# A change to a kernel

A Trainium2 kernel in Tile for eight cores. Each change is traced through the code before it is run; then its result is given, and at the end why.

## The inputs

From the reference program:

~~~python
kernel_name = 'mk_adaln_d2_jaxref_r8_0219d5'
~~~

The reference program's inputs, by name, type and shape, before any split over the cores:

~~~text
L0_attn_x: bfloat16 [8, 512, 128]
L0_attn_norm1_g: bfloat16 [128]
L0_attn_norm1_b: bfloat16 [128]
L0_attn_qkv_w: bfloat16 [384, 128]
L0_attn_proj_w: bfloat16 [128, 128]
L0_attn_proj_b: bfloat16 [128]
L0_attn_norm2_g: bfloat16 [128]
L0_attn_norm2_b: bfloat16 [128]
L0_attn_fc1_w: bfloat16 [512, 128]
L0_attn_fc1_b: bfloat16 [512]
L0_attn_fc2_w: bfloat16 [128, 512]
L0_attn_fc2_b: bfloat16 [128]
L0_ffn_Wg: bfloat16 [8, 128, 512]
L0_ffn_Wu: bfloat16 [8, 128, 512]
L0_ffn_Wd: bfloat16 [8, 512, 128]
L0_c: bfloat16 [8, 128]
L0_wmod: bfloat16 [128, 768]
L1_attn_Wqkv: bfloat16 [128, 384]
L1_attn_Wout: bfloat16 [128, 128]
L1_attn_head_scales: bfloat16 [8]
L1_attn_head_dirs: bfloat16 [8, 3]
L1_ffn_Wq: bfloat16 [16, 64, 128]
L1_ffn_Wk: bfloat16 [16, 64, 128]
L1_ffn_Wv: bfloat16 [8, 64, 128]
L1_ffn_Ws: bfloat16 [16, 8, 128]
L1_ffn_Wd: bfloat16 [16, 8, 128]
L1_ffn_Wo: bfloat16 [8, 128, 64]
L1_c: bfloat16 [8, 128]
L1_wmod: bfloat16 [128, 768]
~~~

## The kernel

This version passes the check below. Parts that the changes do not touch are left out, as marked.

~~~python
import concourse.bass as bass
import concourse.tile as tile
from concourse import mybir
dt = mybir.dt
AF = mybir.ActivationFunctionType
OP = mybir.AluOpType
AX = mybir.AxisListType
# ... lines 8 to 32 stand in the diff
            if nbig[0] % 3 == 0:
                return ps.tile(shape, dtype, name="u", tag="u", bufs=1)
            return ps.tile(shape, dtype, name="big", tag="big", bufs=2)
        def big2(shape, dtype=F32):
# ... lines 37 to 66 stand in the diff
        nc.sync.dma_start(out=aout[:], in_=ins["L1_attn_Wout"][:, :])
        hsb = S([8, 1], BF, "hsb")
        nc.sync.dma_start(out=hsb[:], in_=ins["L1_attn_head_scales"].rearrange("(a b) -> a b", b=1))
# ... lines 70 to 80 stand in the diff
        fo = S([128, 8, 64], BF, "fo")
        nc.sync.dma_start(out=fo[:], in_=ins["L1_ffn_Wo"].rearrange("e f d -> f e d"))
        moe_cm = tc.tile_pool(name="moe", bufs=1)
        moe = moe_cm.__enter__()
        Wg, Wu, Wd = [], [], []
        for e in range(8):
            g = moe.tile([128, 512], F32R, name=f"Wg{e}")
            nc.gpsimd.dma_start(out=g[:], in_=ins["L0_ffn_Wg"][e])
            u = moe.tile([128, 512], F32R, name=f"Wu{e}")
            nc.gpsimd.dma_start(out=u[:], in_=ins["L0_ffn_Wu"][e])
# ... lines 91 to 118 stand in the diff
        nc.gpsimd.affine_select(out=nm_q[:], in_=zer[:], pattern=[[-1, 128]], compare_op=OP.is_ge, fill=-1e30, base=0, channel_multiplier=1)
        nm_k = S([128, 128], BF, "nm_k")
        nc.gpsimd.affine_select(out=nm_k[:], in_=zer[:], pattern=[[1, 128]], compare_op=OP.is_ge, fill=-1e30, base=0, channel_multiplier=-1)
        sel_t = []
        for places in (((0, 16), (33, 49)), ((16, 32),), ((0, 16), (16, 32)), ((33, 49),)):
            t = S([128, 4, 2, 64], BF, "selm")
            nc.gpsimd.memset(t[:], 0.0)
            for a, b in places:
                nc.gpsimd.tensor_copy(t[:, :, :, a:b], eye_f[:].rearrange("p (c g d) -> p c g d", c=4, g=2))
# ... lines 128 to 141 stand in the diff
        scf = S([128, 2], F32, "scf")
        nc.vector.tensor_mul(scf[:], sr[:], vec[:, 10:12])
# ... lines 144 to 302 stand in the diff
        nc.vector.tensor_scalar(fog[:], fo[:], col(1, 5), None, OP.mult)
        foT = S([128, 4, 128], BF, "foT")
        tr(foT, [fog[:, 2 * i : 2 * i + 2, :].rearrange("p e d -> p (e d)") for i in range(4)])
        dirf = S([8, 3], F32, "dirf")
        nc.vector.tensor_copy(dirf[:], dirb[:])
        hsf = S([8, 1], F32, "hsf")
        nc.vector.tensor_copy(hsf[:], hsb[:])
        D = S([8, 8, 16], F32, "D")
        nc.gpsimd.memset(D[:], 0.0)
# ... lines 312 to 348 stand in the diff
        va = L([128, 4, 8, 17], dt.float16, "va")
        nc.gpsimd.memset(va[:, :, :, 16:17], 1.0)
        nc.scalar.copy(va[:, :, :, 0:16], vp[:].rearrange("p j (h d) -> p j h d", d=16))
        qst, kst = [], []
        for c in range(4):
            t = big([128, 2, 512])
            mm(t[:, 0, :], QH[:, c].rearrange("p g r -> p (g r)"), q_hi[:], start=True, stop=False)
            mm(t[:, 0, :], QL[:, c].rearrange("p g r -> p (g r)"), q_lo[:], start=False, stop=True)
            mm(t[:, 1, :], KH[:, c].rearrange("p g r -> p (g r)"), k_hi[:], start=True, stop=False)
            mm(t[:, 1, :], KL[:, c].rearrange("p g r -> p (g r)"), k_lo[:], start=False, stop=True)
            q = L([128, 512], BF, f"qst{c}")
            nc.scalar.copy(q[:], t[:, 0, :])
            k = L([128, 512], BF, f"kst{c}")
            nc.vector.tensor_scalar(k[:], t[:, 1, :], onerow[:], None, OP.add)
            qst.append(q), kst.append(k)
# ... lines 364 to 393 stand in the diff
                        mm(sp[:, g, o : o + N], k[HALF[g], kc * 128 : kc * 128 + 128], qm[HALF[g], kc * 128 : 512], start=True, stop=False, skip_group_check=True)
                    for g in range(2):
# ... lines 396 to 401 stand in the diff
                    for kc in range(qi + 1):
# ... lines 403 to 430 stand in the diff
            m1 = LR([128, 64], F32, "m1")
            nc.vector.reduce_max(m1[:], gv, AX.X)
            ism = LR([128, 64, 8], F32, "ism", bufs=1)
            nc.vector.tensor_tensor(ism[:], gv, m1[:].unsqueeze(2).to_broadcast([128, 64, 8]), OP.is_ge)
            gm2 = LR([128, 64, 8], F32, "gm2", bufs=1)
            nc.vector.scalar_tensor_tensor(gm2[:], ism[:], -1e30, gv, OP.mult, OP.add)
            m2 = LR([128, 64], F32, "m2")
            nc.vector.reduce_max(m2[:], gm2[:], AX.X)
            nc.vector.tensor_tensor(dst, gv, m2[:].unsqueeze(2).to_broadcast([128, 64, 8]), OP.is_ge)
            return gp
        selv = L([128, 64, 8], BF, "selv")
        gp = top2(0, selv[:])
        sg_ = L([128, 4, 128], F32, "sg_")
        nc.vector.tensor_scalar(sg_[:], gp[:], -80.0, None, OP.max)
        nc.scalar.activation(sg_[:], sg_[:], AF.Exp, scale=-1.0)
        nc.scalar.activation(sg_[:], sg_[:], AF.Ln, bias=eps[:, 2:3])
        nc.scalar.activation(sg_[:], sg_[:], AF.Exp, scale=-1.0)
        mix = L([128, 4, 16, 8], BF, "mix")
        nc.vector.tensor_mul(mix[:].rearrange("p j h e -> p (j h) e"), sg_[:].rearrange("p j (h e) -> p (j h) e", e=8), selv[:])
# ... lines 450 to 459 stand in the diff
        def scores(qh, c):
            for k2 in range(2):
                sp = big2([128, 2, 2, 256])
                for kk in range(2):
                    kc = 2 * k2 + kk
                    for i in range(2):
                        mm(sp[:, i, kk, :], kTf[HALF[i], c, kc * 128 : kc * 128 + 128], qTf[HALF[i], c, qh * 256 : qh * 256 + 256], start=True, stop=True)
                pt = LR([128, 2, 2, 256], BF, name="pf", tag="pf", bufs=18)
                nc.scalar.activation(pt[:], sp[:], AF.Exp)
                PF[qh, c, k2] = pt
        def vmix(j, hh, eng):
            tm = LR([128, 8, 64, 8], BF, name="tm", bufs=3)
            eng.tensor_tensor(
                tm[:],
                mix[:, j, hh * 8 : hh * 8 + 8, :].unsqueeze(2).to_broadcast([128, 8, 64, 8]),
# ... lines 475 to 505 stand in the diff
            mo2 = LR([128, 8, 4], BF, name="mo2", bufs=4)
            nc.vector.tensor_mul(mo2[:], mo[:, j, :, 4 * c4 : 4 * c4 + 4], rlf[:, j, 4 * c4 : 4 * c4 + 4].unsqueeze(1).to_broadcast([128, 8, 4]))
            to = LR([128, 8, 64, 4], BF, name="to", bufs=3)
            eng.tensor_tensor(
# ... lines 510 to 512 left out
                OP.mult,
# ... lines 514 to 526 left out
        for qh in range(2):
            u = ps.tile([128, 2, 4, 128], F32, name="u", tag="u", bufs=1)
            js = slice(2 * qh, 2 * qh + 2)
            for c4 in range(4):
                an = LR([128, 2, 64, 4], BF, name="an", bufs=3)
                for c in (2 * c4, 2 * c4 + 1):
                    av = p1([128, 2, 2, 65])
                    for i in range(2):
                        for qi in range(2):
                            for kc in range(4):
                                mm(av[:, i, qi, :], PF[qh, c, kc // 2][:, i, kc % 2, qi * 128 : qi * 128 + 128], V[:, kc, 2 * c + i, :], start=kc == 0, stop=kc == 3)
# ... lines 538 to 543 stand in the diff
                    scores(1, 2 * c4)
# ... lines 545 to 561 stand in the diff
                u = ps.tile([128, 4, 128], F32, name="u", tag="u", bufs=1)
                for c4 in range(4):
                    an = LR([128, 64, 4], BF, name="an2", tag="an", bufs=3)
                    for c in (2 * c4, 2 * c4 + 1):
                        sp = big2([128, 2, 512])
                        for i in range(2):
                            mm(sp[:, i, :], qTf[HALF[i], c, j * 128 : j * 128 + 128], kTf[HALF[i], c, :], start=True, stop=True)
                        nm = LR([128, 2], F32, name="nm")
                        nc.vector.tensor_reduce(nm[:], sp[:], AX.X, OP.max, negate=True)
# ... lines 571 to 573 left out
                        pt = big2([128, 2, 4, 128], BF)
# ... lines 575 to 586 left out
                    mix_out(u, c4 == 0, c4 == 3, an[:], j, c4, nc.vector)
                finish(u[:], j)
        every = L([128, 2, 8, 256], BF, "every")
        ov = out.rearrange("r (p j) f -> p r j f", j=4)
        with tc.collective(replica_groups=[list(range(8))], shared_outs=[every[:]], sems=2) as cc:
            incs = []
            for h in range(2):
                incs.append(cc.remote_dma_broadcast_einops(every[:, h], y[:, 2 * h : 2 * h + 2, :].rearrange("p j f -> p (j f)"), remote_sem=cc.sems[h], repeat="R p f -> S p R f"))
            for h in range(2):
# ... lines 596 to 598 stand in the diff
~~~

## The check

Each version is built for the chip and then run in the instruction-level simulator with its race detector on. The run must end, and the outputs must be finite and agree with the reference within bounds. A version can fail by a data race, a semaphore race, a deadlock, NaN or inf, wrong values, a read of memory that it has not written, or a refusal by the build. The simulator fills memory that was never written with NaN and refuses most reads of bytes that still belong to an earlier tile. Tile gives a tile its slot at its first write; tiles of one tag take their slots in the order in which the code first writes them, while other ready work may be reordered; a deadlock over slots is found when the kernel is built. The race detector takes semaphore waits and drains, with what follows from them, as order. Queue order serves between TensorE's matmuls and transposes, except in the row-tile case below; on another engine it does not order a compute instruction's write after an earlier compute instruction's read, whatever the distance. It also counts as data races, when nothing orders them, two engines on one PSUM bank and 32-partition quadrant, reads included; two matmuls from different row tiles of one tiling mode into one bank and quadrant; and two Pool instructions in which different Q7 cores both read or both write the same 16 partitions, the cores being counted from each operand's start partition. A wait on an engine's compute instruction covers its earlier compute instructions. Most reads of SBUF or PSUM bytes last written under another tensor's name are refused, padding included.

## Change 1, to the kernel above

~~~diff
--- before.py
+++ after.py
@@ -8,25 +8,29 @@
 F32, F32R, BF = dt.float32, dt.float32r, dt.bfloat16
 MESH = ("core_a", "core_b", "hbm")
 SET_EXP = "natural_log_exp_and_others"
+HALF = (slice(0, 64), slice(64, 128))
+COLS = (slice(0, 256), slice(256, 512))
 def input_shard_spec():
     return {
         "L0_attn_x": (MESH, None, None),
         "L0_c": (MESH, None),
         "L1_c": (MESH, None),
     }
-def f32(ap):
-    return ap.bitcast(F32)
 def kernel(tc, ins, outs):
     nc = tc.nc
     out = outs[0]
     PS = bass.MemoryType.PSUM
-    with tc.tile_pool(name="sb", bufs=1) as sb, tc.tile_pool(name="rot", bufs=2) as rot, tc.tile_pool(
-        name="ps", bufs=1, space=PS
-    ) as ps:
+    with tc.tile_pool(name="sb", bufs=1) as sb, tc.tile_pool(name="rot", bufs=2) as rot:
         cnt = [0]
+        ps_cm = tc.tile_pool(name="ps0", bufs=1, space=PS)
+        ps = ps_cm.__enter__()
         def S(shape, dtype=BF, name=None):
             cnt[0] += 1
             return sb.tile(shape, dtype, name=f"{name or 't'}_{cnt[0]}")
+        def b1(shape, dtype=F32):
+            return ps.tile(shape, dtype, name="b1", tag="b1", bufs=6)
+        def w1(shape, dtype=F32):
+            return ps.tile(shape, dtype, name="w1", tag="w1", bufs=2)
         nbig = [0]
         def big(shape, dtype=F32):
             nbig[0] += 1
@@ -37,30 +41,46 @@
             return ps.tile(shape, dtype, name="big", tag="big", bufs=2)
         def p1(shape, dtype=F32):
             return ps.tile(shape, dtype, name="p1", tag="p1", bufs=2)
-        p2 = p1
         mm = nc.tensor.matmul
+        nc.scalar.preload_act_table_set(SET_EXP)
+        ones_f = S([128, 128], F32, "ones_f")
+        nc.gpsimd.memset(ones_f[:], 1.0)
+        eye_f = S([128, 128], F32, "eye_f")
+        nc.gpsimd.affine_select(out=eye_f[:], in_=ones_f[:], pattern=[[-1, 128]], compare_op=OP.is_equal, fill=0.0, base=0, channel_multiplier=1)
+        eye = S([128, 128], BF, "eye")
+        nc.vector.tensor_copy(eye[:], eye_f[:])
+        mean_r = S([128, 128], F32R, "mean_r")
+        nc.vector.tensor_scalar(mean_r[:], ones_f[:], 1.0 / 128, None, OP.mult)
+        cen_r = S([128, 128], F32, "cen_r")
+        nc.vector.tensor_scalar(cen_r[:], eye_f[:], -1.0 / 128, None, OP.add)
+        eps = S([128, 3], F32, "eps")
+        nc.vector.memset(eps[:, 0:1], 1e-5)
+        nc.vector.memset(eps[:, 1:2], 1e-6)
+        nc.vector.memset(eps[:, 2:3], 1.0)
+        bd0 = S([128, 16, 8], F32, "bd0")
+        nc.gpsimd.affine_select(out=bd0[:], in_=ones_f[:].rearrange("p (g d) -> p g d", d=8), pattern=[[-8, 16], [0, 8]], compare_op=OP.is_ge, fill=0.0, base=0, channel_multiplier=1)
+        bd = S([128, 16, 8], F32, "bd")
+        nc.gpsimd.affine_select(out=bd[:], in_=bd0[:], pattern=[[8, 16], [0, 8]], compare_op=OP.is_ge, fill=0.0, base=7, channel_multiplier=-1)
+        bdf = bd[:].rearrange("p g d -> p (g d)")
         x_tok = S([128, 4, 128], BF, "x_tok")
-        nc.sync.dma_start(out=x_tok[:], in_=ins["L0_attn_x"][0].rearrange("(j p) d -> p j d", p=128))
-        rows = S([13, 128], BF, "rows")
-        for i, (nm) in enumerate(["L0_attn_norm1_g", "L0_attn_norm1_b", "L0_attn_proj_b", "L0_attn_norm2_g", "L0_attn_norm2_b", "L0_attn_fc2_b"]):
+        nc.sync.dma_start(out=x_tok[:], in_=ins["L0_attn_x"][0].rearrange("(p j) d -> p j d", j=4))
+        rows = S([12, 128], BF, "rows")
+        nc.scalar.dma_start(out=rows[10:11, :], in_=ins["L0_c"][:, :])
+        nc.scalar.dma_start(out=rows[11:12, :], in_=ins["L1_c"][:, :])
+        wmod = [S([128, 768], BF, "wmod") for _ in range(2)]
+        nc.sync.dma_start(out=wmod[0][:], in_=ins["L0_wmod"][:, :])
+        for i, nm in enumerate(["L0_attn_norm1_g", "L0_attn_norm1_b", "L0_attn_proj_b", "L0_attn_norm2_g", "L0_attn_norm2_b", "L0_attn_fc2_b"]):
             nc.scalar.dma_start(out=rows[i : i + 1, :], in_=ins[nm].rearrange("(a b) -> a b", a=1))
         nc.scalar.dma_start(out=rows[6:10, :], in_=ins["L0_attn_fc1_b"].rearrange("(a b) -> a b", a=4))
-        nc.scalar.dma_start(out=rows[10:11, :], in_=ins["L0_c"][:, :])
-        nc.scalar.dma_start(out=rows[11:12, :], in_=ins["L1_c"][:, :])
-        nc.scalar.dma_start(out=rows[12:13, :], in_=ins["L1_c"][:, :])
-        wmod = []
-        for l in range(2):
-            w = S([128, 768], BF, "wmod")
-            nc.sync.dma_start(out=w[:], in_=ins[f"L{l}_wmod"][:, :])
-            wmod.append(w)
         qkvw = S([128, 3, 128], BF, "qkvw")
-        nc.sync.dma_start(out=qkvw[:], in_=ins["L0_attn_qkv_w"].rearrange("(k p) c -> p k c", p=128))
+        nc.sync.dma_start(out=qkvw[:], in_=ins["L0_attn_qkv_w"].rearrange("(p k) c -> p k c", k=3))
         projw = S([128, 128], BF, "projw")
         nc.sync.dma_start(out=projw[:], in_=ins["L0_attn_proj_w"][:, :])
         fc1w = S([128, 4, 128], BF, "fc1w")
-        nc.sync.dma_start(out=fc1w[:], in_=ins["L0_attn_fc1_w"].rearrange("(k p) c -> p k c", p=128))
+        nc.sync.dma_start(out=fc1w[:], in_=ins["L0_attn_fc1_w"].rearrange("(p k) c -> p k c", k=4))
         fc2w = S([128, 512], BF, "fc2w")
         nc.sync.dma_start(out=fc2w[:], in_=ins["L0_attn_fc2_w"][:, :])
+        nc.sync.dma_start(out=wmod[1][:], in_=ins["L1_wmod"][:, :])
         aqkv = S([128, 384], BF, "aqkv")
         nc.sync.dma_start(out=aqkv[:], in_=ins["L1_attn_Wqkv"][:, :])
         aout = S([128, 128], BF, "aout")
@@ -70,11 +90,11 @@
         dirb = S([8, 3], BF, "dirb")
         nc.sync.dma_start(out=dirb[:], in_=ins["L1_attn_head_dirs"][:, :])
         fq = S([128, 8, 128], BF, "fq")
-        nc.sync.dma_start(out=fq[:], in_=ins["L1_ffn_Wq"].rearrange("(k h) d c -> (h d) k c", h=2))
+        nc.sync.dma_start(out=fq[:], in_=ins["L1_ffn_Wq"].rearrange("h d c -> (h d) c").rearrange("(p k) c -> p k c", k=8))
         fk = S([128, 8, 128], BF, "fk")
-        nc.sync.dma_start(out=fk[:], in_=ins["L1_ffn_Wk"].rearrange("(k h) d c -> (h d) k c", h=2))
+        nc.sync.dma_start(out=fk[:], in_=ins["L1_ffn_Wk"].rearrange("h d c -> (h d) c").rearrange("(p k) c -> p k c", k=8))
         fv = S([128, 4, 128], BF, "fv")
-        nc.sync.dma_start(out=fv[:], in_=ins["L1_ffn_Wv"].rearrange("(k h) d c -> (h d) k c", h=2))
+        nc.sync.dma_start(out=fv[:], in_=ins["L1_ffn_Wv"].rearrange("e d c -> (e d) c").rearrange("(p k) c -> p k c", k=4))
         fs = S([128, 2, 128], BF, "fs")
         nc.sync.dma_start(out=fs[:, 0, :], in_=ins["L1_ffn_Ws"].rearrange("h e c -> (h e) c"))
         nc.sync.dma_start(out=fs[:, 1, :], in_=ins["L1_ffn_Wd"].rearrange("h e c -> (h e) c"))
@@ -91,28 +111,7 @@
             d = moe.tile([128, 4, 128], F32R, name=f"Wd{e}")
             nc.gpsimd.dma_start(out=d[:], in_=ins["L0_ffn_Wd"][e].rearrange("(k p) c -> p k c", p=128))
             Wg.append(g), Wu.append(u), Wd.append(d)
-        nc.scalar.preload_act_table_set(SET_EXP)
-        ones_f = S([128, 128], F32, "ones_f")
-        nc.gpsimd.memset(ones_f[:], 1.0)
-        eye_f = S([128, 128], F32, "eye_f")
-        nc.gpsimd.affine_select(out=eye_f[:], in_=ones_f[:], pattern=[[-1, 128]], compare_op=OP.is_equal, fill=0.0, base=0, channel_multiplier=1)
-        eye = S([128, 128], BF, "eye")
-        nc.vector.tensor_copy(eye[:], eye_f[:])
         ones_b = S([128, 128], BF, "ones_b")
-        nc.vector.tensor_copy(ones_b[:], ones_f[:])
-        mean_r = S([128, 128], F32R, "mean_r")
-        nc.vector.tensor_scalar(mean_r[:], ones_f[:], 1.0 / 128, None, OP.mult)
-        cen_r = S([128, 128], F32, "cen_r")
-        nc.vector.tensor_scalar(cen_r[:], eye_f[:], -1.0 / 128, None, OP.add)
-        eps = S([128, 3], F32, "eps")
-        nc.vector.memset(eps[:, 2:3], 1.0)
-        nc.vector.memset(eps[:, 0:1], 1e-5)
-        nc.vector.memset(eps[:, 1:2], 1e-6)
-        bd0 = S([128, 16, 8], F32, "bd0")
-        nc.gpsimd.affine_select(out=bd0[:], in_=ones_f[:].rearrange("p (g d) -> p g d", d=8), pattern=[[-8, 16], [0, 8]], compare_op=OP.is_ge, fill=0.0, base=0, channel_multiplier=1)
-        bd = S([128, 16, 8], F32, "bd")
-        nc.gpsimd.affine_select(out=bd[:], in_=bd0[:], pattern=[[8, 16], [0, 8]], compare_op=OP.is_ge, fill=0.0, base=7, channel_multiplier=-1)
-        bdf = bd[:].rearrange("p g d -> p (g d)")
         zer = S([128, 128], F32, "zer")
         nc.gpsimd.memset(zer[:], 0.0)
         nm_q = S([128, 128], BF, "nm_q")
@@ -128,14 +127,21 @@
             sel_t.append(t)
         QH, QL, KH, KL = sel_t
         onerow = S([128, 1], F32, "onerow")
-        nc.vector.tensor_add(onerow[:], eye_f[:, 32:33], eye_f[:, 96:97])
-        vps = p1([128, 13], BF)
-        nc.tensor.transpose(vps[:], rows[:], eye[:13, :13])
-        vec = S([128, 13], F32, "vec")
+        nc.gpsimd.tensor_add(onerow[:], eye_f[:, 32:33], eye_f[:, 96:97])
+        x0 = moe.tile([128, 512], F32, name="x0")
+        for h in range(2):
+            xps = b1([128, 2, 128], BF)
+            for i in range(2):
+                nc.tensor.transpose(xps[:, i, :], x_tok[:, 2 * h + i, :], eye[:])
+            nc.vector.tensor_copy(x0[:, COLS[h]], xps[:].rearrange("p a b -> p (a b)"))
+        vps = w1([128, 12], BF)
+        nc.tensor.transpose(vps[:], rows[:], eye[:12, :12])
+        vec = S([128, 12], F32, "vec")
         nc.vector.tensor_copy(vec[:], vps[:])
-        g1, b1, pb, g2, b2, f2b = (vec[:, i : i + 1] for i in range(6))
+        g1, b_1, pb, g2, b_2, f2b = (vec[:, i : i + 1] for i in range(6))
         sc = S([128, 2], F32, "sc")
-        nc.scalar.activation(sc[:], vec[:, 10:12], AF.Exp, scale=-1.0)
+        nc.vector.tensor_scalar(sc[:], vec[:, 10:12], -80.0, None, OP.max)
+        nc.scalar.activation(sc[:], sc[:], AF.Exp, scale=-1.0)
         nc.vector.tensor_scalar(sc[:], sc[:], 1.0, None, OP.add)
         sr = S([128, 2], F32, "sr")
         nc.vector.reciprocal(sr[:], sc[:])
@@ -144,159 +150,173 @@
         scb = S([128, 2, 2], BF, "scb")
         nc.vector.tensor_copy(scb[:, :, 0], scf[:])
         nc.vector.tensor_sub(scb[:, :, 1], scf[:], scb[:, :, 0])
-        mps = p1([128, 2, 6, 2])
+        mods = []
         for l in range(2):
+            mps = w1([128, 6, 2])
             for j in range(6):
-                mm(mps[:, l, j, :], wmod[l][:, j * 128 : (j + 1) * 128], scb[:, l, :], start=True, stop=True)
-        mod = S([128, 2, 6], F32, "mod")
-        nc.vector.tensor_reduce(mod[:], mps[:], AX.X, OP.add)
-        modp = S([128, 2, 6], F32, "modp")
-        nc.vector.tensor_scalar(modp[:], mod[:], 1.0, None, OP.add)
-        ab = S([128, 2, 6], F32, "ab")
-        nc.scalar.activation(ab[:], mod[:], AF.Abs)
-        nc.vector.tensor_scalar(ab[:], ab[:], 0.25, None, OP.max)
-        sg = S([128, 2, 6], F32, "sg")
-        nc.vector.tensor_scalar(sg[:], mod[:], 0.0, 2.0, OP.is_ge, OP.mult)
-        nc.vector.tensor_scalar(sg[:], sg[:], -1.0, None, OP.add)
-        gat = S([128, 2, 6], F32, "gat")
-        nc.vector.tensor_mul(gat[:], sg[:], ab[:])
+                mm(mps[:, j, :], wmod[l][:, j * 128 : (j + 1) * 128], scb[:, l, :], start=True, stop=True)
+            mod = S([128, 6], F32, "mod")
+            nc.vector.tensor_reduce(mod[:], mps[:], AX.X, OP.add)
+            modp = S([128, 6], F32, "modp")
+            nc.vector.tensor_scalar(modp[:], mod[:], 1.0, None, OP.add)
+            ab = S([128, 6], F32, "ab")
+            nc.vector.tensor_scalar(ab[:], mod[:], -1.0, None, OP.mult)
+            nc.vector.tensor_tensor(ab[:], ab[:], mod[:], OP.max)
+            nc.vector.tensor_scalar(ab[:], ab[:], 0.25, None, OP.max)
+            sg = S([128, 6], F32, "sg")
+            nc.vector.tensor_scalar(sg[:], mod[:], 0.0, 2.0, OP.is_ge, OP.mult)
+            gat = S([128, 6], F32, "gat")
+            nc.vector.scalar_tensor_tensor(gat[:], sg[:], -1.0, ab[:], OP.add, OP.mult)
+            mods.append((mod, modp, gat))
         def col(l, j):
-            t = {0: mod, 1: modp, 2: gat, 3: mod, 4: modp, 5: gat}[j]
-            return t[:, l, j : j + 1]
+            return mods[l][j % 3][:, j : j + 1]
         def tr(dst, srcs, evac=None):
             n = len(srcs)
             for s in range(0, n, 8):
                 m = min(8, n - s)
-                t = p2([128, m, 128], BF)
+                t = w1([128, m, 128], BF)
                 for i in range(m):
                     nc.tensor.transpose(t[:, i, :], srcs[s + i], eye[:])
                 (evac or nc.vector.tensor_copy)(dst[:, s : s + m, :], t[:])
-        qkvT = S([128, 3, 128], F32, "qkvT")
-        tr(qkvT, [qkvw[:, i, :] for i in range(3)])
+        def tr_rows(dst, src, k, scale=None):
+            t = w1([128, k, 128], BF)
+            for i in range(k):
+                nc.tensor.transpose(t[:, i, :], src[:, i, :], eye[:])
+            dv = dst.rearrange("c (p k) -> c k p", k=k)
+            if scale is None:
+                nc.vector.tensor_copy(dv, t[:])
+            else:
+                nc.vector.tensor_scalar(dv, t[:], scale, None, OP.mult)
+        qkvT = S([128, 384], F32, "qkvT")
+        tr_rows(qkvT[:], qkvw, 3)
         projT = S([128, 1, 128], F32, "projT")
         tr(projT, [projw[:]])
         fc1T = S([128, 4, 128], F32, "fc1T")
-        tr(fc1T, [fc1w[:, i, :] for i in range(4)])
+        tr_rows(fc1T[:].rearrange("c k p -> c (k p)"), fc1w, 4)
         fc2T = S([128, 4, 128], F32, "fc2T")
         tr(fc2T, [fc2w[:, i * 128 : (i + 1) * 128] for i in range(4)])
-        def layer_norm(src_r, gain, bias, out_tile, perm=False):
-            xc = p1([128, 512])
-            mm(xc[:], cen_r[:], src_r[:], start=True, stop=True)
-            sq = rot.tile([128, 512], F32R, name="sq")
-            nc.scalar.activation(sq[:], xc[:], AF.Square)
-            var = p2([128, 512])
-            mm(var[:], mean_r[:], sq[:], start=True, stop=True)
-            lv = rot.tile([128, 512], F32, name="lv")
-            nc.scalar.activation(lv[:], var[:], AF.Ln, bias=eps[:, 0:1])
-            rs = rot.tile([128, 512], F32, name="rs")
-            nc.scalar.activation(rs[:], lv[:], AF.Exp, scale=-0.5)
-            xn = rot.tile([128, 512], F32, name="xn")
-            nc.vector.tensor_mul(xn[:], xc[:], rs[:])
-            if perm:
-                nc.vector.tensor_scalar(out_tile[:].rearrange("f j p -> f p j"), xn[:].rearrange("f (p j) -> f p j", j=4), gain, bias, OP.mult, OP.add)
-            else:
-                nc.vector.tensor_scalar(out_tile[:], xn[:], gain, bias, OP.mult, OP.add)
-        xps = p1([128, 512], BF)
-        for j in range(4):
-            nc.tensor.transpose(xps[:, j * 128 : (j + 1) * 128], x_tok[:, j, :], eye[:])
-        x0 = moe.tile([128, 512], F32, name="x0")
-        nc.vector.tensor_copy(x0[:], xps[:])
+        def layer_norm(src, gain, bias, dst, bank):
+            xc, rs = [], []
+            for h in range(2):
+                t = bank([128, 256])
+                mm(t[:], cen_r[:], src[:, COLS[h]], start=True, stop=True)
+                xc.append(t)
+            var = []
+            for h in range(2):
+                sq = rot.tile([128, 256], F32R, name="sq")
+                nc.scalar.activation(sq[:], xc[h][:], AF.Square)
+                t = bank([128, 256])
+                mm(t[:], mean_r[:], sq[:], start=True, stop=True)
+                var.append(t)
+            for h in range(2):
+                lv = rot.tile([128, 256], F32, name="lv")
+                nc.scalar.activation(lv[:], var[h][:], AF.Ln, bias=eps[:, 0:1])
+                r = rot.tile([128, 256], F32, name="rs")
+                last = nc.scalar.activation(r[:], lv[:], AF.Exp, scale=-0.5)
+                rs.append(r)
+            for h in range(2):
+                xn = rot.tile([128, 256], F32, name="xn")
+                nc.vector.tensor_mul(xn[:], xc[h][:], rs[h][:])
+                o, view = dst(h)
+                nc.vector.tensor_scalar(o, view(xn[:]), gain, bias, OP.mult, OP.add)
+            return last
+        def plain(t):
+            return lambda h: (t[:, COLS[h]], lambda a: a)
+        def preload_after(inst, table):
+            with tc.issue_after(inst.ins):
+                nc.scalar.preload_act_table_set(table)
+        f2g = S([128, 1], F32, "f2g")
+        nc.vector.tensor_mul(f2g[:], f2b, col(0, 2))
+        x0b = moe.tile([128, 512], F32, name="x0b")
         h1 = moe.tile([128, 512], F32, name="h1")
-        layer_norm(x0, col(0, 1), col(0, 0), h1)
+        layer_norm(x0, col(0, 1), col(0, 0), plain(h1), b1)
         hn = moe.tile([128, 512], F32, name="hn")
-        layer_norm(h1, g1, b1, hn)
-        qps = p1([128, 512])
-        mm(qps[:], qkvT[:, 0, :], hn[:], start=True, stop=True)
-        kv = big([128, 4, 256])
-        for j in range(4):
-            mm(kv[:, j, :], hn[:, j * 128 : (j + 1) * 128], qkvT[:, 1:3, :], start=True, stop=True)
-        ek = moe.tile([128, 4, 128], F32, name="ek")
-        nc.scalar.activation(ek[:], kv[:, :, 0:128], AF.Exp)
-        nc.vector.tensor_scalar(ek[:], ek[:], 1.0, None, OP.min)
+        layer_norm(h1, g1, b_1, plain(hn), b1)
+        nc.vector.tensor_scalar(x0b[:], x0[:], f2g[:], None, OP.add)
+        q1 = moe.tile([128, 512], F32, name="q1")
         k1 = moe.tile([128, 4, 128], F32, name="k1")
-        nc.vector.scalar_tensor_tensor(k1[:], kv[:, :, 0:128], 0.0, ek[:], OP.max, OP.add)
         v1 = moe.tile([128, 4, 129], F32, name="v1")
         nc.gpsimd.memset(v1[:, :, 128:129], 1.0)
-        nc.scalar.copy(v1[:, :, 0:128], kv[:, :, 128:256])
-        eq = moe.tile([128, 512], F32, name="eq")
-        nc.scalar.activation(eq[:], qps[:], AF.Exp)
-        nc.vector.tensor_scalar(eq[:], eq[:], 1.0, None, OP.min)
-        q1 = moe.tile([128, 512], F32, name="q1")
-        nc.vector.scalar_tensor_tensor(q1[:], qps[:], 0.0, eq[:], OP.max, OP.add)
-        kvf = p2([128, 129])
+        def elu1(dst, src, name):
+            e = moe.tile([128, 256], F32, name=name, bufs=2)
+            ev = e[:].rearrange("p (a b) -> p a b", a=src.shape[1]) if len(src.shape) == 3 else e[:]
+            nc.vector.tensor_scalar(ev, src, 0.0, None, OP.min)
+            nc.scalar.activation(e[:], e[:], AF.Exp)
+            nc.vector.scalar_tensor_tensor(dst, src, 0.0, ev, OP.max, OP.add)
+        kvs, qps = [], []
+        for h in range(2):
+            kv = b1([128, 2, 256])
+            for i in range(2):
+                j = 2 * h + i
+                mm(kv[:, i, :], hn[:, j * 128 : (j + 1) * 128], qkvT[:, 128:384], start=True, stop=True)
+            kvs.append(kv)
+        for h in range(2):
+            js = slice(2 * h, 2 * h + 2)
+            elu1(k1[:, js, :], kvs[h][:, :, 0:128], "ek")
+            nc.scalar.copy(v1[:, js, 0:128], kvs[h][:, :, 128:256])
+        for h in range(2):
+            qp = b1([128, 256])
+            mm(qp[:], qkvT[:, 0:128], hn[:, COLS[h]], start=True, stop=True)
+            qps.append(qp)
+        kvf = b1([128, 129])
         for j in range(4):
             mm(kvf[:], k1[:, j, :], v1[:, j, :], start=j == 0, stop=j == 3)
+        for h in range(2):
+            elu1(q1[:, COLS[h]], qps[h][:], "eq")
         kvb = moe.tile([128, 128], F32, name="kvb")
         nc.vector.tensor_mul(kvb[:], kvf[:, 0:128], bdf)
         ksb = moe.tile([128, 128], F32, name="ksb")
         nc.vector.tensor_scalar(ksb[:], bdf, kvf[:, 128:129], None, OP.mult)
-        den = p2([128, 512])
-        mm(den[:], ksb[:], q1[:], start=True, stop=True)
-        num = p1([128, 512])
-        mm(num[:], kvb[:], q1[:], start=True, stop=True)
-        ld = rot.tile([128, 512], F32, name="lv")
-        nc.scalar.activation(ld[:], den[:], AF.Ln, bias=eps[:, 1:2])
-        rd = rot.tile([128, 512], F32, name="rs")
-        nc.scalar.activation(rd[:], ld[:], AF.Exp, scale=-1.0)
         at = moe.tile([128, 512], F32, name="at")
-        nc.vector.tensor_mul(at[:], num[:], rd[:])
-        yps = p1([128, 512])
-        mm(yps[:], projT[:, 0, :], at[:], start=True, stop=True)
         x1 = moe.tile([128, 512], F32, name="x1")
-        nc.vector.scalar_tensor_tensor(x1[:], yps[:], pb, h1[:], OP.add, OP.add)
+        x1b = moe.tile([128, 512], F32, name="x1b")
+        den, num = [], []
+        for h in range(2):
+            t = b1([128, 256])
+            mm(t[:], ksb[:], q1[:, COLS[h]], start=True, stop=True)
+            den.append(t)
+            t = b1([128, 256])
+            mm(t[:], kvb[:], q1[:, COLS[h]], start=True, stop=True)
+            num.append(t)
+        for h in range(2):
+            ld = rot.tile([128, 256], F32, name="lv")
+            nc.scalar.activation(ld[:], den[h][:], AF.Ln, bias=eps[:, 1:2])
+            rd = rot.tile([128, 256], F32, name="rs")
+            nc.scalar.activation(rd[:], ld[:], AF.Exp, scale=-1.0)
+            nc.vector.tensor_mul(at[:, COLS[h]], num[h][:], rd[:])
+        for h in range(2):
+            t = b1([128, 256])
+            mm(t[:], projT[:, 0, :], at[:, COLS[h]], start=True, stop=True)
+            nc.vector.scalar_tensor_tensor(x1[:, COLS[h]], t[:], pb, h1[:, COLS[h]], OP.add, OP.add)
         h2 = moe.tile([128, 512], F32, name="h2")
-        layer_norm(x1, g2, b2, h2)
+        last = layer_norm(x1, g2, b_2, plain(h2), b1)
+        preload_after(last, "gelu_and_others")
+        nc.vector.scalar_tensor_tensor(x1b[:], x1[:], col(0, 2), x0b[:], OP.mult, OP.add)
         ge = moe.tile([128, 4, 512], F32, name="ge")
+        for h in range(2):
+            for i2 in range(2):
+                gp = b1([128, 2, 256])
+                for i in range(2):
+                    mm(gp[:, i, :], fc1T[:, 2 * i2 + i, :], h2[:, COLS[h]], start=True, stop=True)
+                for i in range(2):
+                    last = nc.scalar.activation(ge[:, 2 * i2 + i, COLS[h]], gp[:, i, :], AF.Gelu, bias=vec[:, 6 + 2 * i2 + i : 7 + 2 * i2 + i])
+        X1 = moe.tile([128, 512], F32, name="X1")
+        for h in range(2):
+            zp = b1([128, 256])
+            for i in range(4):
+                mm(zp[:], fc2T[:, i, :], ge[:, i, COLS[h]], start=i == 0, stop=i == 3)
+            nc.vector.scalar_tensor_tensor(X1[:, COLS[h]], zp[:], col(0, 2), x1b[:, COLS[h]], OP.mult, OP.add)
+        preload_after(last, SET_EXP)
+        fqT = S([128, 8, 128], BF, "fqT")
+        tr_rows(fqT[:].rearrange("c k p -> c (k p)"), fq, 8, 0.125)
+        fkT = S([128, 8, 128], BF, "fkT")
+        tr_rows(fkT[:].rearrange("c k p -> c (k p)"), fk, 8)
+        fvT = S([128, 64, 8], BF, "fvT")
+        t = w1([128, 4, 8, 16], BF)
         for i in range(4):
-            gp = p1([128, 512])
-            mm(gp[:], fc1T[:, i, :], h2[:], start=True, stop=True)
-            nc.scalar.activation(ge[:, i, :], gp[:], AF.Gelu, bias=vec[:, 6 + i : 7 + i])
-        zps = big([128, 512])
+            nc.tensor.transpose(t[:, i, :, :].rearrange("c e d -> c (e d)"), fv[:, i, :], eye[:])
         for i in range(4):
-            mm(zps[:], fc2T[:, i, :], ge[:, i, :], start=i == 0, stop=i == 3)
-        z1 = rot.tile([128, 512], F32, name="xn")
-        nc.vector.scalar_tensor_tensor(z1[:], zps[:], f2b, x1[:], OP.add, OP.add)
-        X1 = moe.tile([128, 512], F32, name="X1")
-        nc.vector.scalar_tensor_tensor(X1[:], z1[:], col(0, 2), x0[:], OP.mult, OP.add)
-        nc.scalar.preload_act_table_set(SET_EXP)
-        hm = moe.tile([128, 512], F32R, name="hm")
-        layer_norm(X1, col(0, 4), col(0, 3), hm)
-        acc = p1([128, 512])
-        acs = []
-        def down(n):
-            mm(acc[:], Wd[n // 4][:, n % 4, :], acs[n][:], start=n == 0, stop=n == 31)
-        for n in range(32):
-            e, fc = n // 4, n % 4 * 128
-            gu = big([128, 2, 512])
-            mm(gu[:, 0, :], Wg[e][:, fc : fc + 128], hm[:], start=True, stop=True)
-            mm(gu[:, 1, :], Wu[e][:, fc : fc + 128], hm[:], start=True, stop=True)
-            if n >= 2:
-                down(n - 2)
-            sl = moe.tile([128, 512], F32, name="sl", bufs=3)
-            nc.scalar.activation(sl[:], gu[:, 0, :], AF.Silu)
-            ac = moe.tile([128, 512], F32R, name="ac", bufs=4)
-            nc.vector.tensor_mul(ac[:], gu[:, 1, :], sl[:])
-            acs.append(ac)
-        down(30)
-        down(31)
-        X2 = S([128, 512], F32, "X2")
-        nc.vector.scalar_tensor_tensor(X2[:], acc[:], col(0, 5), X1[:], OP.mult, OP.add)
-        moe_cm.__exit__(None, None, None)
-        l1_cm = tc.tile_pool(name="l1a", bufs=1, reuse_waits="tile")
-        l1 = l1_cm.__enter__()
-        def L(shape, dtype, name):
-            return l1.tile(shape, dtype, name=name)
-        def LR(shape, dtype, name, tag=None, bufs=2):
-            return l1.tile(shape, dtype, name=name, tag=tag or name, bufs=bufs)
-        fqT = S([128, 8, 128], BF, "fqT")
-        tr(fqT, [fq[:, i, :] for i in range(8)], evac=lambda o, i: nc.vector.tensor_scalar(o, i, 0.125, None, OP.mult))
-        fkT = S([128, 8, 128], BF, "fkT")
-        tr(fkT, [fk[:, i, :] for i in range(8)])
-        fvT = S([128, 64, 8], BF, "fvT")
-        t = p2([128, 4, 128], BF)
-        for i in range(4):
-            nc.tensor.transpose(t[:, i, :], fv[:, i, :], eye[:])
-        nc.vector.tensor_copy(fvT[:], t[:].rearrange("p k (h d) -> p d (k h)", h=2))
+            nc.vector.tensor_copy(fvT[:, i::4, :], t[:, i].rearrange("c e d -> c d e"))
         fsT = S([128, 2, 128], F32, "fsT")
         tr(fsT, [fs[:, i, :] for i in range(2)])
         fog = S([128, 8, 64], BF, "fog")
@@ -312,37 +332,68 @@
         nc.vector.tensor_mul(D[:, :, 0:3], eye_f[0:8, 0:8].unsqueeze(2).to_broadcast([8, 8, 3]), dirf[:].unsqueeze(1).to_broadcast([8, 8, 3]))
         hD = S([8, 8, 16], F32, "hD")
         nc.vector.tensor_scalar(hD[:], D[:], hsf[:], None, OP.mult)
-        gm = p1([128, 128])
+        gm = w1([128, 128])
         mm(gm[:], D[:].rearrange("p a b -> p (a b)"), hD[:].rearrange("p a b -> p (a b)"), start=True, stop=True)
         M = S([128, 128], F32, "M")
         nc.vector.scalar_tensor_tensor(M[:], eye_f[:], 0.25, gm[:], OP.mult, OP.add)
-        wqT_ps = p2([128, 128], BF)
+        wqT_ps = w1([128, 128], BF)
         nc.tensor.transpose(wqT_ps[:], aqkv[:, 0:128], eye[:])
         wqT = S([128, 128], F32, "wqT")
         nc.vector.tensor_copy(wqT[:], wqT_ps[:])
-        wq2 = p1([128, 128])
+        wq2 = w1([128, 128])
         mm(wq2[:], wqT[:], M[:], start=True, stop=True)
         Wq2 = S([128, 128], F32, "Wq2")
         nc.vector.tensor_copy(Wq2[:], wq2[:])
-        nc.scalar.preload_act_table_set(SET_EXP)
         wkv = S([128, 256], F32, "wkv")
         nc.vector.tensor_copy(wkv[:], aqkv[:, 128:384])
         aoutf = S([128, 128], F32, "aoutf")
         nc.vector.tensor_copy(aoutf[:], aout[:])
+        hm = moe.tile([128, 512], F32R, name="hm")
+        last = layer_norm(X1, col(0, 4), col(0, 3), plain(hm), b1)
+        preload_after(last, "silu_and_others")
+        ps_cm.__exit__(None, None, None)
+        ps_cm = tc.tile_pool(name="ps", bufs=1, space=PS, reuse_waits="tile")
+        ps = ps_cm.__enter__()
+        acc = p1([128, 512])
+        acs = []
+        def down(n):
+            mm(acc[:], Wd[n // 4][:, n % 4, :], acs[n][:], start=n == 0, stop=n == 31)
+        for n in range(32):
+            e, fc = n // 4, n % 4 * 128
+            gu = big([128, 2, 512])
+            mm(gu[:, 0, :], Wg[e][:, fc : fc + 128], hm[:], start=True, stop=True)
+            mm(gu[:, 1, :], Wu[e][:, fc : fc + 128], hm[:], start=True, stop=True)
+            if n >= 2:
+                down(n - 2)
+            sl = moe.tile([128, 512], F32, name="sl", bufs=3)
+            last = nc.scalar.activation(sl[:], gu[:, 0, :], AF.Silu)
+            ac = moe.tile([128, 512], F32R, name="ac", bufs=4)
+            nc.vector.tensor_mul(ac[:], gu[:, 1, :], sl[:])
+            acs.append(ac)
+        down(30)
+        down(31)
+        preload_after(last, SET_EXP)
+        X2 = S([128, 512], F32, "X2")
+        for h in range(2):
+            ps_ = slice(64 * h, 64 * h + 64)
+            nat = lambda a: a.rearrange("f (j p) -> f p j", j=4)[:, ps_, :]
+            nc.vector.scalar_tensor_tensor(X2[:, COLS[h]].rearrange("f (p j) -> f p j", j=4), nat(acc[:]), col(0, 5), nat(X1[:]), OP.mult, OP.add)
+        moe_cm.__exit__(None, None, None)
+        l1_cm = tc.tile_pool(name="l1a", bufs=1, reuse_waits="tile")
+        l1 = l1_cm.__enter__()
+        def L(shape, dtype, name):
+            return l1.tile(shape, dtype, name=name)
+        def LR(shape, dtype, name, tag=None, bufs=2):
+            return l1.tile(shape, dtype, name=name, tag=tag or name, bufs=bufs)
         ha = S([128, 512], F32, "ha")
-        layer_norm(X2, col(1, 1), col(1, 0), ha)
-        qp = p1([128, 512])
-        mm(qp[:], Wq2[:], ha[:], start=True, stop=True)
-        kp = p1([128, 512])
-        mm(kp[:], wkv[:, 0:128], ha[:], start=True, stop=True)
-        def split(src, name):
-            hi = L([128, 512], BF, name + "h")
-            nc.scalar.copy(hi[:], src[:])
-            lo = L([128, 512], BF, name + "l")
-            nc.vector.tensor_sub(lo[:], src[:], hi[:])
-            return hi, lo
-        q_hi, q_lo = split(qp, "q")
-        k_hi, k_lo = split(kp, "k")
+        layer_norm(X2, col(1, 1), col(1, 0), plain(ha), p1)
+        qk = big([128, 2, 512])
+        q_hi, q_lo, k_hi, k_lo = (L([128, 512], BF, nm) for nm in ("q_hi", "q_lo", "k_hi", "k_lo"))
+        for h in range(2):
+            for i, (w, hi, lo) in enumerate(((Wq2[:], q_hi, q_lo), (wkv[:, 0:128], k_hi, k_lo))):
+                mm(qk[:, i, COLS[h]], w, ha[:, COLS[h]], start=True, stop=True)
+                nc.scalar.copy(hi[:, COLS[h]], qk[:, i, COLS[h]])
+                nc.vector.tensor_sub(lo[:, COLS[h]], qk[:, i, COLS[h]], hi[:, COLS[h]])
         vp = p1([128, 4, 128])
         for j in range(4):
             mm(vp[:, j, :], ha[:, j * 128 : (j + 1) * 128], wkv[:, 128:256], start=True, stop=True)
@@ -364,30 +415,31 @@
         att = L([128, 4, 8, 16], F32, "att")
         Z = L([128, 4, 4, 128], BF, "Z")
         nc.gpsimd.memset(Z[:], 0.0)
-        HALF = (slice(0, 64), slice(64, 128))
-        for c in range(4):
+        qms, Ps = {}, {}
+        def row_max(c):
             q, k = qst[c], kst[c]
-            def smax(sp, qi, o):
-                N = 128 * (qi + 1)
-                for g in range(2):
-                    mm(sp[:, g, o : o + N], q[HALF[g], qi * 128 : N], k[HALF[g], 0:N], start=True, stop=False, skip_group_check=True)
-                for g in range(2):
-                    mm(sp[:, g, o + qi * 128 : o + N], eye[:], nm_q[:], start=False, stop=True, skip_group_check=True)
-                nc.vector.tensor_reduce(Z[:, c, qi, 32::64], sp[:, :, o : o + N], AX.X, OP.max, negate=True)
             for group in (((3, 0),), ((2, 0), (0, 384)), ((1, 0),)):
                 sp = big([128, 2, 512])
                 for qi, o in group:
-                    smax(sp, qi, o)
+                    N = 128 * (qi + 1)
+                    for g in range(2):
+                        mm(sp[:, g, o : o + N], q[HALF[g], qi * 128 : N], k[HALF[g], 0:N], start=True, stop=False, skip_group_check=True)
+                    for g in range(2):
+                        mm(sp[:, g, o + qi * 128 : o + N], eye[:], nm_q[:], start=False, stop=True, skip_group_check=True)
+                    nc.vector.tensor_reduce(Z[:, c, qi, 32::64], sp[:, :, o : o + N], AX.X, OP.max, negate=True)
             tp = p1([128, 4, 128], BF)
             for qi in range(4):
                 nc.tensor.transpose(tp[:, qi, :], Z[:, c, qi, :], eye[:])
-            qm = LR([128, 512], BF, name="qm", bufs=3)
+            qm = LR([128, 512], BF, "qm", bufs=3)
             nc.vector.tensor_add(qm[:], q[:], tp[:].rearrange("p a b -> p (a b)"))
+            qms[c] = qm
+        def probs(c):
+            k, qm = kst[c], qms[c]
             P = [None] * 4
             for group in (((0, 0),), ((1, 0), (3, 384)), ((2, 0),)):
                 sp = big([128, 2, 512])
                 w = sum(512 - 128 * kc for kc, o in group)
-                pt = LR([128, 2, 512], BF, name=f"pa{group[0][0]}", tag=f"pa{group[0][0]}")
+                pt = LR([128, 2, 512], BF, f"pa{group[0][0]}")
                 for kc, o in group:
                     N = 512 - 128 * kc
                     for g in range(2):
@@ -396,6 +448,9 @@
                         mm(sp[:, g, o : o + 128], eye[:], nm_k[:], start=False, stop=True, skip_group_check=True)
                     P[kc] = (pt, o)
                 nc.scalar.activation(pt[:, :, 0:w], sp[:, :, 0:w], AF.Exp)
+            Ps[c] = P
+        def weigh(c):
+            P = Ps[c]
             op_ = p1([128, 2, 4, 17])
             for g in range(2):
                 for qi in range(4):
@@ -403,28 +458,36 @@
                         pt, o = P[kc]
                         o += (qi - kc) * 128
                         mm(op_[:, g, qi, :], pt[:, g, o : o + 128], va[:, kc, 2 * c + g, :], start=kc == 0, stop=kc == qi)
-            rl = LR([128, 2, 4], F32, name="rl", bufs=4)
+            rl = LR([128, 2, 4], F32, "rl", bufs=4)
             nc.vector.reciprocal(rl[:], op_[:, :, :, 16])
             nc.vector.tensor_mul(att[:, :, 2 * c : 2 * c + 2, :].rearrange("p j h d -> p h j d"), op_[:, :, :, 0:16], rl[:].unsqueeze(3).to_broadcast([128, 2, 4, 16]))
-        tps = p2([128, 512])
-        for j in range(4):
-            nc.tensor.transpose(tps[:, j * 128 : (j + 1) * 128], att[:, j, :, :].rearrange("p h d -> p (h d)"), eye_f[:])
-        aT = L([128, 512], F32, "aT")
-        nc.vector.tensor_copy(aT[:], tps[:])
-        op2 = p1([128, 512])
-        mm(op2[:], aoutf[:], aT[:], start=True, stop=True)
+        row_max(0)
+        for c in range(4):
+            if c < 3:
+                row_max(c + 1)
+            probs(c)
+            weigh(c)
+        aT = S([128, 512], F32, "aT")
         X3 = S([128, 512], F32, "X3")
-        nc.vector.scalar_tensor_tensor(X3[:], op2[:], col(1, 2), X2[:], OP.mult, OP.add)
+        for h in range(2):
+            tps = p1([128, 256])
+            for i in range(2):
+                nc.tensor.transpose(tps[:, i * 128 : (i + 1) * 128], att[:, 2 * h + i, :, :].rearrange("p h d -> p (h d)"), eye_f[:])
+            nc.scalar.copy(aT[:, COLS[h]], tps[:])
+        for h in range(2):
+            op2 = p1([128, 256])
+            mm(op2[:], aoutf[:], aT[:, COLS[h]], start=True, stop=True)
+            nc.vector.scalar_tensor_tensor(X3[:, COLS[h]], op2[:], col(1, 2), X2[:, COLS[h]], OP.mult, OP.add)
         l1_cm.__exit__(None, None, None)
         l1_cm = tc.tile_pool(name="l1", bufs=1, reuse_waits="tile")
         l1 = l1_cm.__enter__()
         hr = L([128, 4, 128], F32, "hr")
-        layer_norm(X3, col(1, 4), col(1, 3), hr, perm=True)
+        layer_norm(X3, col(1, 4), col(1, 3), lambda h: (hr[:, :, HALF[h]].rearrange("f j p -> f p j"), lambda a: a.rearrange("f (p j) -> f p j", j=4)), p1)
         hb = L([128, 4, 128], BF, "hb")
         nc.vector.tensor_copy(hb[:], hr[:])
         hbf = hb[:].rearrange("p j t -> p (j t)")
         def top2(i, dst):
-            gp = big([128, 4, 128])
+            gp = big2([128, 4, 128])
             for j in range(4):
                 mm(gp[:, j, :], hr[:, j, :], fsT[:, i, :], start=True, stop=True)
             gv = gp[:].rearrange("p j (g e) -> p (j g) e", e=8)
@@ -450,10 +513,6 @@
         pv = L([128, 4, 512], BF, "pv")
         V = L([128, 4, 16, 65], BF, "V")
         nc.gpsimd.memset(V[:, :, :, 64:65], 1.0)
-        for j in range(4):
-            pp = p1([128, 512])
-            mm(pp[:], hb[:, j, :], fvT[:].rearrange("p d e -> p (d e)"), start=True, stop=True)
-            nc.scalar.copy(pv[:, j, :], pp[:])
         qTf = L([128, 8, 512], BF, "qTf")
         kTf = L([128, 8, 512], BF, "kTf")
         PF = {}
@@ -475,31 +534,43 @@
                 pv[:, j, :].rearrange("p (d e) -> p d e", e=8).unsqueeze(1).to_broadcast([128, 8, 64, 8]),
                 OP.mult,
             )
+            return tm
+        def vsum(j, hh, tm):
             vs = p1([128, 8, 64])
             for e in range(8):
                 mm(vs[:], eye[:], tm[:].rearrange("p h d e -> p e (h d)")[:, e, :], start=e == 0, stop=e == 7)
             nc.scalar.copy(V[:, j, hh * 8 : hh * 8 + 8, 0:64], vs[:])
         def project(c):
-            a = p1([128, 512])
-            mm(a[:], fqT[:, c, :], hbf, start=True, stop=True)
-            nc.scalar.copy(qTf[:, c, :], a[:])
-            b = p1([128, 512])
-            mm(b[:], fkT[:, c, :], hbf, start=True, stop=True)
-            nc.vector.tensor_copy(kTf[:, c, :], b[:])
-        vmix(0, 0, nc.vector)
-        vmix(3, 1, nc.gpsimd)
-        project(0)
-        project(1)
+            t = ps.tile([128, 2, 512], F32, name="u", tag="u", bufs=1)
+            mm(t[:, 0, :], fqT[:, c, :], hbf, start=True, stop=True)
+            mm(t[:, 1, :], fkT[:, c, :], hbf, start=True, stop=True)
+            nc.scalar.copy(qTf[:, c, :], t[:, 0, :])
+            if c < 4:
+                nc.scalar.copy(kTf[:, c, :], t[:, 1, :])
+            else:
+                nc.vector.tensor_copy(kTf[:, c, :], t[:, 1, :])
+        for j in range(4):
+            pp = p1([128, 512])
+            mm(pp[:], hb[:, j, :], fvT[:].rearrange("p d e -> p (d e)"), start=True, stop=True)
+            nc.scalar.copy(pv[:, j, :], pp[:])
         mo = L([128, 4, 8, 16], BF, "mo")
-        order = [(0, 1), (1, 0), (1, 1), (2, 0), (2, 1), (3, 0)]
-        for c in range(8):
-            scores(0, c)
-            if c + 2 < 8:
-                project(c + 2)
-            if c < 6:
-                vmix(*order[c], nc.vector if c != 4 else nc.gpsimd)
-            if c == 5:
+        for c in range(3):
+            project(c)
+        for hh in range(2):
+            pool_tm = vmix(3, hh, nc.gpsimd)
+            for j in range(3):
+                vsum(j, hh, vmix(j, hh, nc.vector))
+                if hh == 0:
+                    scores(0, j)
+                    project(j + 3)
+            if hh == 0:
+                project(6)
+                project(7)
+                scores(0, 3)
                 top2(1, mo[:].rearrange("p j e h -> p j h e"))
+            vsum(3, hh, pool_tm)
+            scores(0, 4 + 2 * hh)
+            scores(0, 5 + 2 * hh)
         rlf = L([128, 4, 16], F32, "rlf")
         y = L([128, 4, 128], BF, "y")
         def mix_out(u, first, last, an, j, c4, eng):
@@ -538,6 +609,18 @@
                     nc.vector.reciprocal(rlf[:, js, 2 * c : 2 * c + 2].rearrange("p q i -> p i q"), av[:, :, :, 64])
                     o = 2 * (c % 2)
                     nc.scalar.copy(an[:, :, :, o : o + 2].rearrange("p q d i -> p i q d"), av[:, :, :, 0:64])
+                if qh == 1 and c4 == 3:
+                    okf = L([128, 64], F32, "okf")
+                    rlv = rlf[:].rearrange("p a b -> p (a b)")
+                    nc.vector.tensor_scalar(okf[:], rlv, 1e-30, None, OP.is_ge)
+                    okc = L([128, 1], F32, "okc")
+                    oks = L([128, 64], F32, "oks")
+                    nc.vector.scalar_tensor_tensor(oks[:], rlv, 1e25, okf[:], OP.is_le, OP.mult)
+                    nc.vector.reduce_sum(okc[:], oks[:], AX.X)
+                    okp = p1([128, 1])
+                    mm(okp[:], ones_f[:], okc[:], start=True, stop=True)
+                    flag = L([1, 1], dt.int32, "flag")
+                    nc.vector.tensor_copy(flag[:], okp[0:1, :])
                 for qi in range(2):
                     mix_out(u[:, qi], c4 == 0, c4 == 3, an[:, qi], 2 * qh + qi, c4, nc.gpsimd if qi and c4 in (0, 2) else nc.vector)
                 if qh == 0:
@@ -545,17 +628,6 @@
                     scores(1, 2 * c4 + 1)
             for qi in range(2):
                 finish(u[:, qi], 2 * qh + qi)
-        okf = L([128, 64], F32, "okf")
-        rlv = rlf[:].rearrange("p a b -> p (a b)")
-        nc.vector.tensor_scalar(okf[:], rlv, 1e-30, None, OP.is_ge)
-        okc = L([128, 1], F32, "okc")
-        oks = L([128, 64], F32, "oks")
-        nc.vector.scalar_tensor_tensor(oks[:], rlv, 1e25, okf[:], OP.is_le, OP.mult)
-        nc.vector.reduce_sum(okc[:], oks[:], AX.X)
-        okp = p1([128, 1])
-        mm(okp[:], ones_f[:], okc[:], start=True, stop=True)
-        flag = L([1, 1], dt.int32, "flag")
-        nc.vector.tensor_copy(flag[:], okp[0:1, :])
         safe = nc.values_load(flag[:], min_val=0, max_val=8192)
         with tc.If(safe < 8192):
             for j in range(4):
@@ -596,3 +668,4 @@
                 cc.wait_inc(cc.sems[h], incs[h], acquire=[every[:, h]])
                 (nc.sync, nc.scalar)[h].dma_start(out=ov[:, :, 2 * h : 2 * h + 2, :], in_=every[:, h].rearrange("p r (j f) -> p r j f", f=128))
         l1_cm.__exit__(None, None, None)
+        ps_cm.__exit__(None, None, None)
~~~

### Trace

1. The hunks in order.
   - Header: `HALF` and `COLS` become module names. `f32` goes. The PSUM pool becomes `ps0`, with helpers `b1` (6 slots) and `w1` (2).
   - Loads: `p2` goes and the constants move up. `x_tok`, `qkvw`, `fc1w`, `fq`, `fk` and `fv` load as `(p k)`. `rows` shrinks to 12.
   - Constants: the old block goes. The tile `ones_b` stays but its copy goes.
   - Modulation: per-layer `mods`, a new `col`, and `tr_rows`.
   - L0: halves of 256 columns, a new `layer_norm(src, gain, bias, dst, bank)`, `elu1`, and table preloads.
   - MoE: L1 weight preparation moves ahead of it, the PSUM pool is swapped for `ps`, and `X2` is written in natural order.
   - L1 attention: split into `row_max`, `probs` and `weigh`; `aT` and `X3` by halves.
   - Mixer: new order for `project`, `vmix`, `vsum` and `scores`; the flag calculation moves into the last `c4` trip.
   - End: `ps_cm.__exit__`.

2. Token order. Does the new load shuffle tokens wrongly? `"(p j) d -> p j d", j=4` puts token 4p+j in column j*128+p. L0's attention sums over all tokens and the MoE is per token, so column order does not matter there. `X2` reads `"f (j p) -> f p j"` for p in 64h..64h+63 and writes `X2[:, COLS[h]]` as `(p j)`. For h=1, p=64, j=0 the source column is 64 and the destination is 256, which is token 4*64. Natural order is back before the causal layer. The final `hr[:, :, HALF[h]]` is again [j, p], matching `out.rearrange("r (p j) f -> p r j f", j=4)`.

3. Weight order. `qkvw` row 3p+k is written through `"c (p k) -> c k p"`, so `qkvT` columns are natural and `qkvT[:, 128:384]` is k and v. `fc1T` is natural too, and its bias `vec[:, 6 + 2 * i2 + i]` follows chunk 2*i2+i. `fq` and `fk` with k=8 give chunk c = heads 2c, 2c+1, as before. For `fv`, row 4p+k has e = p//16 and d = 4*(p%16)+k; `fvT[:, i::4, :]` takes 16 values of d by 8 of e from `t[:, i]`, which agrees.

4. Modulation. `col(l, j)` is `mods[l][j % 3][:, j : j + 1]`: 0 and 3 give `mod`, 1 and 4 `modp`, 2 and 5 `gat`, the same as the removed dictionary. `gat` is (sg−1)*|mod| clamped at 0.25, with sg in {0, 2}. That is equal to the old form.

5. `ones_b` loses its only printed writer. Is it read? No printed line reads it; the left-out parts cannot be judged. The same holds for uses of `p2` or `f32` there.

6. PSUM space. `ps0`: 6 + 2 = 8 one-bank slots; the largest is `w1([128, 8, 128], BF)` at 2048 bytes. `ps`: `p1` 2 banks, `big` 2 slots of 2 banks, `u` one slot of 2 banks, total 8. Both fit exactly.

7. `layer_norm` in `ps0`. The first loop writes `xc[0]` and `xc[1]`, the second `var[0]` and `var[1]`. Both `xc` tiles must last until `nc.vector.tensor_mul(xn[:], xc[h][:], rs[h][:])` in the fourth loop. That is 4 tiles live at once, and `b1` has 6 slots. The calls on `x0`, `h1`, `x1` and `X1` pass `b1`, so they have room.

8. Attention in L0. `kvs` 2, `qps` 2 and `kvf` 1 are five live. The `den`/`num` tiles are four, after readers of the earlier ones that need none of the new tiles. `gp` and `zp` recycle freely. Nothing blocks there.

9. `layer_norm` in `ps`. The call is `layer_norm(X2, col(1, 1), col(1, 0), plain(ha), p1)`. Does `p1` have four slots? Its body is `ps.tile(shape, dtype, name="p1", tag="p1", bufs=2)`, so it has two. A [128, 256] fp32 tile is 1 KiB, but each tile takes a whole slot; two halves do not share one.
   - h=0: `mm(t[:], cen_r[:], src[:, COLS[0]])` takes slot A.
   - h=1: the same for `xc[1]`, slot B.
   - Next first write of tag `p1`: `mm(t[:], mean_r[:], sq[:])` for `var[0]`. It needs slot A back.
   - Slot A's tile `xc[0]` is released after its last reader, `tensor_mul(xn[:], xc[0][:], rs[0][:])`.
   - `rs[0]` is the Exp of `lv[0]`, and `lv[0]` is `activation(lv[:], var[0][:], AF.Ln, ...)`.
   - So `var[0]` waits for `xn[0]`, which waits for `rs[0]`, `lv[0]` and then `var[0]`.

10. Could slot order or reordering break the cycle? Tiles of one tag are first written in code order, so `var[0]` cannot go ahead of `xc[1]`. The code order is xc, xc, var, var. Slot B does not help: `xc[1]`'s last reader is `xn[1]`, which needs `var[1]`, written after `var[0]`. `reuse_waits="tile"` adds no slots. The old version took one full-width `xc` and one `var`, exactly two, which is why it fitted.

11. Later places. `layer_norm(X3, ..., p1)` has the same cycle. `row_max(c + 1)` ahead of `probs(c)` holds no PSUM tile across the two: `tp` is read by `qm`, which has 3 buffers. `project` uses tag `u` with two ordinary readers, so it recycles. The mixer writes all of `V` except its ones column (a memset) through `vsum` before the weighted sums; `PF` holds 16 tiles of tag `pf` with 18 slots before the second half starts.

12. Operands. The new Pool instruction `nc.gpsimd.tensor_add(onerow[:], ...)` reads SBUF only. Transposes write bf16 into bf16 PSUM tiles with even counts. The Trainium skill says a transposed word lands in its place when runs are even and aligned; 128, 12 and 16 are even. The copies out of PSUM take a single PSUM input each.

13. Weighing. The unseen lines leave a small doubt over removed names, but the printed lines contain a certain cycle: two slots of `p1`, both held by `xc`, while `var[0]` needs one to let either go. It holds on every schedule and is found when slots are allotted at build time, before any value is compared. The forecast is a deadlock over PSUM slots in the L1 layer norm on `X2`.

Verdict before the run: it deadlocks (chance of passing: 4 in 100).

### Result

The version deadlocked.

~~~text
concourse.bass_interp.DeadlockException: Deadlock detected!
Tile p1_894 (needed by I-895, InstMatmult from kernel.py::209) is waiting for a slot of tag 'p1' (without tag= or offset=, a tile's tag is its name) of pool 'ps' (bufs=2); all of that tag's slots are held by p1_888, p1_890.
If the tiles on a line above must be live at the same time, raise bufs= for their tag or give some of them another tag.
Core 0, ins I-899, InstMatmult from kernel.py::209 deadlocked waiting for instruction I-895, InstMatmult from kernel.py::209 to start in instruction I-899
Core 0, ins I-901, InstActivation from kernel.py::213 deadlocked waiting for instruction I-895, InstMatmult from kernel.py::209 to complete in instruction I-901
Core 0, ins I-903, InstActivation from kernel.py::215 deadlocked waiting for instruction I-901, InstActivation from kernel.py::213 to complete in instruction I-903
Core 0, ins I-905, InstActivation from kernel.py::213 deadlocked waiting for instruction I-899, InstMatmult from kernel.py::209 to complete in instruction I-905
Core 0, ins I-905, InstActivation from kernel.py::213 deadlocked waiting for instruction I-901, InstActivation from kernel.py::213 to start in instruction I-905
Core 0, ins I-907, InstActivation from kernel.py::215 deadlocked waiting for instruction I-905, InstActivation from kernel.py::213 to complete in instruction I-907
Core 0, ins I-907, InstActivation from kernel.py::215 deadlocked waiting for instruction I-903, InstActivation from kernel.py::215 to start in instruction I-907
Core 0, ins I-909, InstTensorTensor from kernel.py::219 deadlocked waiting for instruction I-903, InstActivation from kernel.py::215 to complete in instruction I-909
Core 0, ins I-910, InstTensorScalarPtr from kernel.py::221 deadlocked waiting for instruction I-909
~~~

## Trying a fix

Step 9 found this fault. Tile p1_894 is var[0], needed by the mean_r matmul I-895 at kernel.py::209; p1_888 and p1_890 are xc[0] and xc[1] of the X2 call, holding both slots. Step 11's X3 call has the same cycle. Both calls therefore draw var from tag "big", whose two slots suffice.

~~~diff
--- before.py
+++ after.py
@@ -196,5 +196,5 @@
         fc2T = S([128, 4, 128], F32, "fc2T")
         tr(fc2T, [fc2w[:, i * 128 : (i + 1) * 128] for i in range(4)])
-        def layer_norm(src, gain, bias, dst, bank):
+        def layer_norm(src, gain, bias, dst, bank, var_bank=None):
             xc, rs = [], []
             for h in range(2):
@@ -206,5 +206,5 @@
                 sq = rot.tile([128, 256], F32R, name="sq")
                 nc.scalar.activation(sq[:], xc[h][:], AF.Square)
-                t = bank([128, 256])
+                t = (var_bank or bank)([128, 256])
                 mm(t[:], mean_r[:], sq[:], start=True, stop=True)
                 var.append(t)
@@ -387,5 +387,5 @@
             return l1.tile(shape, dtype, name=name, tag=tag or name, bufs=bufs)
         ha = S([128, 512], F32, "ha")
-        layer_norm(X2, col(1, 1), col(1, 0), plain(ha), p1)
+        layer_norm(X2, col(1, 1), col(1, 0), plain(ha), p1, big2)
         qk = big([128, 2, 512])
         q_hi, q_lo, k_hi, k_lo = (L([128, 512], BF, nm) for nm in ("q_hi", "q_lo", "k_hi", "k_lo"))
@@ -483,5 +483,5 @@
         l1 = l1_cm.__enter__()
         hr = L([128, 4, 128], F32, "hr")
-        layer_norm(X3, col(1, 4), col(1, 3), lambda h: (hr[:, :, HALF[h]].rearrange("f j p -> f p j"), lambda a: a.rearrange("f (p j) -> f p j", j=4)), p1)
+        layer_norm(X3, col(1, 4), col(1, 3), lambda h: (hr[:, :, HALF[h]].rearrange("f j p -> f p j"), lambda a: a.rearrange("f (p j) -> f p j", j=4)), p1, big2)
         hb = L([128, 4, 128], BF, "hb")
         nc.vector.tensor_copy(hb[:], hr[:])
~~~

Both xc tiles keep the two p1 slots, while both var tiles take the two big slots. Earlier gu and score tiles there have readers that need nothing from the norm. PSUM stays at 8 banks, and big2 leaves the nbig rotation alone. The X1 call keeps b1. Residual risk lies in a second fault that the deadlock hid, such as a left-out read of ones_b; the printed lines show none. Chance of passing: 82 in 100.

The patched version passed the check.

The run confirms that two `big` slots carry the `var` tiles for both calls, on `X2` and `X3`. It ran no version on a chip. The patch cures the fault and keeps every `xc` and `var` half in a bank of its own. What it gives up is some slot freedom: each `var` tile, 1 KiB per partition and so half a bank of data, occupies a two-bank `big` slot until its `AF.Ln` has read it. The first `top2` tile of that tag would wait for the norm anyway, since its matmuls read `hr`.

## Why change 1 failed

Tiles of one tag share its `bufs` slots, and a slot comes free only after its tile's last use, which for the `xc` and `var` tiles here is their last reader. The new `layer_norm` writes both `xc` tiles before its first `var` tile, so a tag that serves both needs at least three slots. The rule comes from the message and the code. Before the change, one full-width `xc` and one `var` fitted the two slots of `p1`.

On a chip. The build stops while the instructions are being ordered, so no program exists and nothing reaches a chip.

The trace in hindsight. Step 9 decided it, with step 10 closing the ways out.

False: step 12's "Transposes write bf16 into bf16 PSUM tiles" does not hold for the `tps` transposes, which move the fp32 `att` with `eye_f` into an fp32 `p1` tile; the forecast did not rest on it.

Step 11's second cycle, on `X3`, was not reached by the first run; the patched version mends both calls together. It restores neither `p2` nor `f32` and it builds, so no left-out line needs those names. It leaves `ones_b` unwritten and passes, so nothing that the check executes depends on that tile.

To carry over. When a helper takes tiles from a tag chosen by its caller, count at each first write the tiles that cannot be released before it, add the new one, and compare with `bufs` of every tag the helper is called with. Here two `xc` tiles and `var[0]` make three, which fit the six slots of `b1` and not the two of `p1`; `var[1]` could take the slot of `var[0]` once `lv[0]` has read it.
